# A change to a kernel

A Trainium2 kernel in raw Bass. Each change is traced through the code before it is run; then its result is given, and at the end why.

## The inputs

From the reference program:

~~~python
kernel_name = 'mk_cond_resid_d1_seqx_r2_6301cc'
_drawn_inputs = setup_inputs
def setup_inputs(seed: int=0):
    np.random.seed(seed)
    _w = jnp.asarray
    def _rec_inputs():
        import jax
        import jax.numpy as jnp
        _rk = jax.random.key(seed)
        x = -0.0002928 + 1 * jax.random.normal(jax.random.fold_in(_rk, 1), (8, 512, 512), jnp.float32)
        _lenS = 512 - jax.random.randint(jax.random.fold_in(_rk, 7), (8,), 0, max(1, 512 // 4) + 1, jnp.int32)
        _lenS2 = 512 - jax.random.randint(jax.random.fold_in(_rk, 8), (8,), 0, max(1, 512 // 4) + 1, jnp.int32)
        cond_1024 = 0.0061147 + 1.02565 * jax.random.normal(jax.random.fold_in(_rk, 11), (8, 512), jnp.float32)
        return (x, cond_1024)
    x, cond_1024 = _rec_inputs()
    def _L0_cond_setup():
        import jax, jax.numpy as jnp
        import numpy as np
        D_MODEL = 512
        NUM_HEADS = 16
        HEAD_DIM = D_MODEL // NUM_HEADS
        def _split_heads(t):
            B, S, _ = t.shape
            return t.reshape(B, S, NUM_HEADS, HEAD_DIM).transpose(0, 2, 1, 3)
        key = jax.random.key(seed)
        ks = jax.random.split(key, 8)
        B, S = (4, 512)
        scale = 1.0 / np.sqrt(D_MODEL)
        return {'x': jax.random.normal(ks[0], (B, S, D_MODEL), jnp.float32), 'tokens': jax.random.normal(ks[1], (B, 1, D_MODEL), jnp.float32), 'Wq': jax.random.normal(ks[2], (D_MODEL, D_MODEL), jnp.float32) * scale, 'bq': jnp.zeros((D_MODEL,), jnp.float32), 'Wk': jax.random.normal(ks[3], (D_MODEL, D_MODEL), jnp.float32) * scale, 'bk': jnp.zeros((D_MODEL,), jnp.float32), 'Wv': jax.random.normal(ks[4], (D_MODEL, D_MODEL), jnp.float32) * scale, 'bv': jnp.zeros((D_MODEL,), jnp.float32)}
    _L0_cond_all = _L0_cond_setup()
    _L0_cond_in = {k: v for k, v in _L0_cond_all.items() if k in ('Wq', 'bq', 'Wk', 'bk', 'Wv', 'bv')}
    del _L0_cond_all
    return {'x': x, 'cond_1024': cond_1024, 'L0_cond_Wq': _L0_cond_in['Wq'], 'L0_cond_bq': _L0_cond_in['bq'], 'L0_cond_Wk': _L0_cond_in['Wk'], 'L0_cond_bk': _L0_cond_in['bk'], 'L0_cond_Wv': _L0_cond_in['Wv'], 'L0_cond_bv': _L0_cond_in['bv']}
def setup_inputs(seed=0):
    import zlib
    import numpy as np
    out = dict(_drawn_inputs(seed))
    spreads = {'L0_cond_bq': (0.0, 0.38), 'L0_cond_bk': (0.0, 0.8), 'L0_cond_bv': (0.0, 0.1)}
    factors = {}
    for name, (base, spread) in spreads.items():
        noise = np.random.default_rng([zlib.crc32(name.encode()), seed]).standard_normal(out[name].shape)
        drawn = base * np.exp(spread * noise) if base else spread * noise
        out[name] = jnp.asarray(drawn.astype(out[name].dtype))
    for name, factor in factors.items():
        out[name] = (out[name] * factor).astype(out[name].dtype)
    return out
~~~

## The kernel

This version passes the check below. Parts that the changes do not touch are left out, as marked.

~~~python
from contextlib import ExitStack
import concourse.bass as bass
from concourse import mybir
F32 = mybir.dt.float32
F32R = mybir.dt.float32r
ALU = mybir.AluOpType
ACT = mybir.ActivationFunctionType
AXX = mybir.AxisListType.X
P = 128
B, S, D = 8, 512, 512
H, HD = 16, 32
KC = D // P
G = B * KC
NSLOT = 3
NB = 2
SLOTS = 16
SCALE = float(HD) ** -0.5
FIN = 4
HALF = S // 2
WARM, V_AHEAD, Q_LO_BEHIND, OPENING = 4, 8, 22, 25
FIRST_ORDER = ((0, 0, 6), (1, 0, 3), (0, 6, 12), (1, 3, 12))
FIRST_MAXIMA = (0, 1, 1, 1, 2, 1, 1, 1, 1, 1, 1, 1, 1, 1, 1, 1)
MAX_LEAD = 9
FIRST_PROJ = (1, 2, 3, 3, 3, 3, 3, 2, 2, 2, 2, 2, 2, 2, 2, 2)
PROJ = (1, 1, 2, 2, 3, 3, 3, 3, 3, 3, 3, 2, 2, 2, 2, 1)
VALUES_AT, TOTALS_BEHIND = 1, 1
TURN_AT = 8
V_AT, X_COND_AT, X_AT, Q_HI_AT, K_HI_AT = 6, 2, 4, 10, 16
Q_LO_AT, K_LO_AT = 11, 17
FINISH_AT = (1, 1, 1, 1)
SUMS_AT = (4, 6)
BIAS_AT = 3
EARLY = 7
MAXIMA = ((1, 1, 1, 2, 1, 0, 2, 0, 1, 1, 1, 1, 2, 1, 0, 2),
          (1, 1, 2, 1, 1, 1, 0, 2, 0, 2, 0, 2, 1, 1, 1, 1),
          (1, 2, 2, 2, 0, 2, 0, 2, 0, 1, 1, 2, 1, 1, 1, 1),
          (1, 1, 1, 1, 2, 0, 0, 1, 0, 2, 1, 1, 0, 2, 1, 1),
          (1, 0, 1, 1, 1, 1, 1, 1, 0, 1, 1, 0, 1, 0, 0, 1),
          (1, 1, 0, 1, 1, 1, 0, 1, 1, 1, 0, 0, 0, 0, 0, 0))
LATE = (("q", 28), ("k", 28), ("q", 29), ("k", 29), ("q", 30), ("k", 30), ("q", 31), ("k", 31),
        ("v", 28), ("v", 29), ("v", 30), ("v", 31))
LATE_PROJ = ((1, 0, 3, 4, 4, 3, 3, 3, 0, 4, 1, 2, 3, 1, 2, 4),
             (0, 0, 4, 0, 4, 4, 1, 5, 1, 3, 1, 3, 2, 1, 1, 1),
             (2, 1, 5, 2, 4, 3, 2, 4, 4, 0, 3, 3, 1, 2, 1, 1),
             (1, 0, 1, 2, 4, 1, 5, 3, 1, 3, 2, 1, 2, 3, 1, 1),
             (1, 2, 1, 2, 0, 0, 0, 0, 0, 0, 0, 0, 0, 0, 0, 0))
LATE_HI = ((4, 10), (15, 22), (31, 34), (39, 43))
LATE_LO = ((5, 13), (16, 24), (32, 34), (40, 47))
LATE_V = (50, 57, 67, 69)
END_VALUES_AT = ((5, 13), (15,), (3, 7))
END_TURN_AT = 5
END_SUMS_AT = 11
POOL_ADDS = 2
END_BANKS = ((1, 7, 3), (2, 12, 4))
LAST_EARLY = (0, 1)
LAST_ORDER = (0, 2, 3)
def cond_attention(nc, xT, condT, wqT, wkT, wvT, biasT, outT):
    with ExitStack() as ctx:
        def sb(name, shape, dt=F32):
            return ctx.enter_context(nc.sbuf_tensor(name, shape, dt))
        def sem(name):
            return ctx.enter_context(nc.semaphore(name))
        Qs = sb("Qs", [P, NSLOT, 4, S], F32R)
        Ks = sb("Ks", [P, NSLOT, 4, S], F32R)
        Pt = sb("Pt", [P, KC, 4, S])
        A = sb("A", [P, 4, S])
        room = nc.sbuf_base
        sb("weights", [P, 6, KC, D])
        after = room + 4 * 4 * KC * D
        Wh = nc.alloc_sbuf_tensor_at("Wh", [P, 2, KC, D], F32R, offset=room)
        Wl = nc.alloc_sbuf_tensor_at("Wl", [P, 2, KC, D], F32R, offset=room + 4 * 2 * KC * D)
        Wvh = nc.alloc_sbuf_tensor_at("Wvh", [P, KC, D], F32R, offset=after)
        Wvl = nc.alloc_sbuf_tensor_at("Wvl", [P, KC, D], F32R, offset=after + 4 * KC * D)
        Pt2 = nc.alloc_sbuf_tensor_at("Pt2", [P, KC, 4, S], F32, offset=room)
        A2 = nc.alloc_sbuf_tensor_at("A2", [P, 4, S], F32, offset=after)
        ends = nc.alloc_sbuf_tensor_at("ends", [P, 4, S], F32, offset=after + 4 * KC * D)
        Xh = sb("Xh", [P, 2, KC, S], F32R)
        Xl = sb("Xl", [P, 2, KC, S], F32R)
        V = sb("V", [P, 2, KC, D])
        xr = sb("xr", [P, 2, S])
        hi = sb("hi", [P, 2, S], F32R)
        lo = sb("lo", [P, 2, S], F32R)
        res = sb("res", [P, S])
        rr = sb("rr", [P, S])
        ot = sb("ot", [P, S])
        rc = sb("rc", [P, 16])
        mf = sb("mf", [P, 2, 16])
        mx = sb("mx", [P, 2, 32], F32R)
        mt = sb("mt", [P, 2, 32])
        ones = sb("ones", [P, HD])
        cond = sb("cond", [P, KC, B])
        cT = sb("cT", [P, KC, 32])
        sel = sb("sel", [P, 32])
        part_sums = sb("part_sums", [P, 2, 4, 16])
        bqk = sb("bqk", [P, 3, KC])
        b2 = sb("b2", [P, 2, KC])
        vb = sb("vb", [P, KC, B])
        bank = [ctx.enter_context(nc.psum_tensor(f"bank{i}", [P, 512], F32)) for i in range(8)]
        MXB = bank[0:2]
        STB = bank[2:4]
        OB = bank[4:6]
        RB = bank[6:8]
        d_c = sem("d_c")
        d_b = sem("d_b")
        d_w = [[sem(f"d_w{i}{kc}") for kc in range(KC)] for i in range(3)]
        d_x0 = [sem(f"d_x0{kc}") for kc in range(KC)]
        d_x = [sem(f"d_x{i}") for i in range(2)]
        d_st = [[sem(f"d_st{i}{qk}") for qk in range(2)] for i in range(NSLOT + 1)]
        d_mr = [sem(f"d_mr{i}") for i in range(2)]
        d_ks = sem("d_ks")
        d_res = sem("d_res")
        d_res_last = sem("d_res_last")
        d_out = sem("d_out")
        p_sel = sem("p_sel")
        p_ks = sem("p_ks")
        p_cT = sem("p_cT")
        p_w = sem("p_w")
        p_x = sem("p_x")
        p_mh = sem("p_mh")
        p_ml = sem("p_ml")
        p_a = sem("p_a")
        a_tc = sem("a_tc")
        a_w = sem("a_w")
        a_wv = sem("a_wv")
        a_x = sem("a_x")
        a_xc = sem("a_xc")
        a_hi = sem("a_hi")
        a_v = sem("a_v")
        a_e = sem("a_e")
        v_c = sem("v_c")
        v_z = sem("v_z")
        v_b2 = sem("v_b2")
        v_vb = sem("v_vb")
        v_w = sem("v_w")
        v_x = sem("v_x")
        v_lo = sem("v_lo")
        v_mx = sem("v_mx")
        v_mt = sem("v_mt")
        v_s = sem("v_s")
        v_f = sem("v_f")
        v_a = sem("v_a")
        v_mh = sem("v_mh")
        v_ml = sem("v_ml")
        a_rb = sem("a_rb")
        v_h = sem("v_h")
        p_h = sem("p_h")
        t_tc = sem("t_tc")
        t_vb = sem("t_vb")
        t_pj = sem("t_pj")
        t_vj = sem("t_vj")
        t_mx = sem("t_mx")
        t_st = sem("t_st")
        t_pv = sem("t_pv")
        t_l = sem("t_l")
        wdram = [wqT, wkT, wvT]
        wraw = [Pt[:, 0, :, :], Pt[:, 1, :, :], V[:, 1, :, :]]
        xraw = Pt[:, 3, :, :]
        turns = {}
        AHEAD = {("q", 1): STB[0], ("k", 1): STB[1]}
        def ring_bank(use):
            return AHEAD[use] if use in AHEAD else RB[turns[use] % NB]
        def freed(use):
            kind, g = use
            return {"q": (v_lo, 2 * g + 1), "k": (v_lo, 2 * g + 2), "v": (a_v, g + 1)}[kind]
        def v_bank():
            return ring_bank(("v", G - 1))
        def other_bank():
            return ring_bank(("v", G - 2))
# ... lines 169 to 178 left out
        def st_bank(u):
            return (STB + [v_bank(), MXB[1]])[st_bank_of[u]] if u >= SLOTS * (G - 3) else STB[st_bank_of[u]]
        def o_bank(g):
            return {G - 3: other_bank(), G - 2: OB[1], G - 1: OB[0]}[g] if g >= G - 3 else OB[g % 2]
        def sums_bank(g):
            return MXB[0] if g == G - 2 else o_bank(G - 3)
        def hi_part(qk, g):
            return A[:, qk, :].bitcast(F32R) if g == 1 else hi[:, qk, :]
        def lo_part(qk, g):
            return A[:, 2 + qk, :].bitcast(F32R) if g == 1 else lo[:, qk, :]
        def parts_before(g):
            return {0: None, 1: None, 2: 0}.get(g, g - 1)
        def stack_home(g):
            if g < G - 4:
                return g % NSLOT, g // NSLOT + 1
            return (NSLOT, 1) if g == G - 4 else ((g - 4) % NSLOT, (g - 4) // NSLOT + 2)
        def stack_before(g):
            return g - NSLOT if g < G - 4 else g - 4
        def stack_landed(e, qk, g):
            home, n = stack_home(g)
            e.wait_ge(d_st[home][qk], 16 * (3 * n + (n - 1 if qk == 0 else 0)))
        def stacked(qk, g):
            home, _ = stack_home(g)
            return (Xh, Xl)[qk][:, 0, :, :] if home == NSLOT else (Qs, Ks)[qk][:, home, :, :]
        def maxima_at(t, n):
            return FIRST_MAXIMA[n] if t == 0 else 1 if t < G - EARLY else MAXIMA[t - (G - EARLY)][n] if t < G - 1 else 0
        def exponentials(g):
            return Pt2 if g in (G - 3, G - 1) else Pt
        def added_up(g):
            return {G - 4: V[:, 0, :, :], G - 3: A2[:, :, :], G - 1: V[:, 0, :, :]}.get(g, A[:, :, :])
        def res_rows(g):
            i = g - (G - 4)
            return (hi, lo)[i // 2][:, i % 2, :].bitcast(F32) if i >= 0 else res[:, :]
        def out_rows(g):
            return ends[:, g - (G - 4), :] if g >= G - 4 else ot[:, :]
        def st_unit(g, kc, j):
            return SLOTS * g + 4 * kc + j + 1
        def finished(g, i):
            return FIN * g + i
        def due(t, n, at, ahead, first=0):
            g = t - at // SLOTS + ahead
            return g if n == at % SLOTS and first <= g < G else None
        def projected(t, n, at, late_at):
            for g in (t + 3, t + 2):
                if 3 <= g < G - 4 and SLOTS * (g - 3) + at == SLOTS * t + n:
                    return g
            for g, slot in enumerate(late_at, G - 4):
                if SLOTS * (G - EARLY) + slot == SLOTS * t + n:
                    return g
            return None
        def tensor_program(e):
            order = []
            def take(use):
                if use in AHEAD:
                    return ring_bank(use)
                turns[use] = len(order)
                order.append(use)
                if len(order) > NB:
                    e.wait_ge(*freed(order[-1 - NB]))
                return ring_bank(use)
            def x_wait(b, kc):
                if b == 0:
                    e.wait_ge(v_x, kc + 1)
                else:
                    e.wait_ge(p_x, KC * (b - 1) + kc + 1)
            def project_qk(qk, g, n):
                b, c = divmod(g, KC)
                kc, i = divmod(n, 3)
                use = ("qk"[qk], g)
                if n == 0:
                    take(use)
                if g == 0 and kc > 1:
                    i = (0, 2, 1)[i]
                if b == 0 and kc == 0:
                    weights_wait(qk, c, i)
                if g == 0 and qk == 0 and i < 2:
                    e.wait_ge((a_x, v_x)[i], kc + 1)
                if b >= 1 and c == 0 and qk == 0 and i == 0:
                    x_wait(b, kc)
                w, x = ((Wh, Xh), (Wh, Xl), (Wl, Xh))[i]
                m = e.matmul(ring_bank(use)[:, :], w[:, qk, c, kc * P:(kc + 1) * P], x[:, b % 2, kc, :],
                             start=(n == 0), stop=(n == 11))
                if n == 11:
                    m.then_inc(t_pj, 1)
            def weights_wait(qk, c, i):
                if i == 0:
                    e.wait_ge(a_w, 2 * c + qk + 1)
                elif i == 2 and c < 2:
                    e.wait_ge(v_w, 2 * c + qk + 1)
                elif i == 2:
                    e.wait_ge(p_w, KC + 2 * (c - 2) + qk + 1)
            def warm_up():
                e.wait_ge(v_c, 1)
                for i in range(WARM):
                    e.matmul(MXB[0][:, 0:256], res[:, 0:P], res[:, 0:256], start=True, stop=True)
            def condition():
                e.wait_ge(p_cT, 1)
                for kc in range(KC):
                    e.wait_ge(d_w[2][kc], 16)
                for kc in range(KC):
                    m = e.matmul(OB[1][32 * kc:32 * kc + 32, :], cT[:, kc, :], wraw[2][:, kc, :], start=True, stop=True)
                m.then_inc(t_tc, 1)
            def condition_sum(bk):
                e.wait_ge(p_sel, 5)
                e.wait_ge(a_tc, 1)
                for c in range(KC):
                    for j in range(4):
                        m = e.matmul(bk[32 * j:32 * j + 32, 32 + c * B:32 + (c + 1) * B],
                                     rr[:, c * P + 32 * j:c * P + 32 * j + 32], sel[:, 0:B], start=True, stop=True)
                m.then_inc(t_vb, 1)
            def project_v(g, n):
                b, c = divmod(g, KC)
                kc, i = divmod(n, 3)
                use = ("v", g)
                if n == 0:
                    take(use)
                if i == 0 and g == 0:
                    e.wait_ge(p_w, kc + 1)
                if i == 0 and c == 0:
                    x_wait(b, kc)
                x, w = ((Xh, Wvh), (Xl, Wvh), (Xh, Wvl))[i]
                m = e.matmul(ring_bank(use)[:, :], x[:, b % 2, kc, c * P:(c + 1) * P], w[:, kc, :],
                             start=(n == 0), stop=(n == 11))
                if n == 11:
                    m.then_inc(t_vj, 1)
            def project(kind, g, n):
                if kind == "v":
                    project_v(g, n)
                else:
                    project_qk("qk".index(kind), g, n)
            def maxima(u, total=None):
                g, m = divmod(u, SLOTS)
                qc, j = divmod(m, 4)
                q, k = stacked(0, g), stacked(1, g)
                if u >= 2:
                    e.wait_ge(v_mx, u - 1)
                if total is not None:
                    e.wait_ge(v_f, finished(total, 1))
                if m == 0:
                    stack_landed(e, 0, g)
                    stack_landed(e, 1, g)
                    if g < NSLOT:
                        e.wait_ge(p_ks, g + 1)
                        e.wait_ge(v_z, g + 1)
                    if g == G - 4:
                        e.wait_ge(d_ks, 48)
                e.matmul(MXB[u % 2][:, :], q[:, j, qc * P:(qc + 1) * P], k[:, j, :],
                         start=True, stop=True).then_inc(t_mx, 1)
            def scores(g, n):
                kc, j = divmod(n, 4)
                q, k = stacked(0, g), stacked(1, g)
                if n == 0:
                    e.wait_ge(d_mr[g % 2], 64 * (g // 2 + 1))
                u = SLOTS * g + n
                if st_bank_before[u] >= 0:
                    e.wait_ge(a_e, st_bank_before[u] + 1)
                elif u < 2:
                    e.wait_ge(v_lo, 3 + u)
                elif st_bank_of[u] == 2:
                    e.wait_ge(a_v, G)
                else:
                    e.wait_ge(v_mx, SLOTS * G)
                e.matmul(st_bank(u)[:, :], k[:, j, kc * P:(kc + 1) * P], q[:, j, :],
                         start=True, stop=True).then_inc(t_st, 1)
            def values(g, chunks):
                b, c = divmod(g, KC)
                if 0 in chunks:
                    if g == G - 3:
                        e.wait_ge(v_ml, 1)
                    elif g >= G - 2:
                        e.wait_ge(v_f, finished(g - 3, FIN))
                    elif g >= 2:
                        e.wait_ge(v_f, finished(g - 2, FIN))
                if g == 1 and 0 in chunks:
                    e.wait_ge(v_vb, 1)
                for kc in chunks:
                    if c == 0:
                        e.wait_ge(a_v, KC * b + kc + 1)
                    e.wait_ge(a_e, st_unit(g, kc, 3))
                    for j in range(4):
                        h = 4 * c + j
                        m = e.matmul(o_bank(g)[32 * j:32 * j + 32, :], V[:, b % 2, kc, h * HD:(h + 1) * HD],
                                     exponentials(g)[:, kc, j, :], start=(kc == 0), stop=(kc == KC - 1))
                    m.then_inc(t_pv, 1)
            def totals(g, bk):
                e.wait_ge(v_s, 2 * (g + 1))
                for j in range(4):
                    m = e.matmul(bk[32 * j:32 * j + 32, 0:16], sel[:, :], part_sums[:, g % 2, j, :],
                                 start=True, stop=True)
                m.then_inc(t_l, 1)
            def end_totals(g):
                e.wait_ge(v_mx, SLOTS * G)
                e.wait_ge(v_f, finished(g - 1, 1))
                totals(g, MXB[0])
            def last_sums(g, parts):
                for kc in parts:
                    if kc == 0:
                        if g == G - 1:
                            e.wait_ge(v_f, finished(G - 3, FIN))
                            e.wait_ge(v_a, 1)
                        else:
                            e.wait_ge(v_f, finished(G - 3, 1))
                            e.wait_ge(p_a, 3 * g + POOL_ADDS)
                    else:
# ... lines 383 to 387 left out
                if KC - 1 in parts:
                    m.then_inc(t_l, 1)
            warm_up()
            for qk, n0, n1 in FIRST_ORDER:
                for n in range(n0, n1):
                    project_qk(qk, 0, n)
            for qk in (0, 1):
                for n in range(12):
                    project_qk(qk, 1, n)
            condition()
            first = [(k, g, n) for k, g in (("v", 0), ("v", 1), ("v", 2), ("q", 2), ("k", 2)) for n in range(12)]
            for k, g, n in first[:V_AHEAD]:
                project(k, g, n)
            done = V_AHEAD
            for u in range(OPENING):
                maxima(u)
                for k, g, n in first[done:done + 2]:
                    project(k, g, n)
                done += 2
            for k, g, n in first[done:]:
                project(k, g, n)
            u, held = OPENING, None
            for t in range(G):
                i = t - (G - 3)
                if t < G - EARLY:
                    work = [(k, t + 3, n) for k in "vqk" for n in range(12)]
                    done = 0
                elif t == G - EARLY:
                    work = [(k, g, n) for k, g in LATE for n in range(12)]
                    done = 0
                for n in range(SLOTS):
                    scores(t, n)
                    count = 0
                    if t < G - EARLY:
                        count = (PROJ if t else FIRST_PROJ)[n]
                    elif t < G - 2:
                        count = LATE_PROJ[t - (G - EARLY)][n]
                    todo = work[done:done + count]
                    done += len(todo)
                    for m in range(maxima_at(t, n)):
                        if m > 0:
                            for k, g, p in todo[:1]:
                                project(k, g, p)
                            todo = todo[1:]
                        maxima(u, held)
                        u, held = u + 1, None
                    for k, g, p in todo:
                        project(k, g, p)
                    if i < 0 and n == VALUES_AT and t >= 1:
                        values(t - 1, range(TOTALS_BEHIND))
                        if t >= 2:
                            e.wait_ge(v_mx, u - 1)
                            totals(t - 2, MXB[u % 2])
                            held = t - 2
                        values(t - 1, range(TOTALS_BEHIND, KC))
                        if t == 1:
                            condition_sum(OB[1])
                    elif i < 0:
                        pass
                    elif i == 0 and n == END_VALUES_AT[i][0]:
                        values(t - 1, (0, 1, 2, 3) if len(END_VALUES_AT[i]) == 1 else (0, 1))
                    elif n == END_VALUES_AT[i][0]:
                        values(t - 1, (0,))
                        end_totals(t - 3)
                        values(t - 1, (1, 2, 3) if len(END_VALUES_AT[i]) == 1 else (1,))
                    elif n in END_VALUES_AT[i] and t < G - 1:
                        values(t - 1, (2, 3))
                    elif n in END_VALUES_AT[i]:
                        values(t - 1, (2,))
                        end_totals(G - 3)
                        values(t - 1, (3,))
                    if t == G - 1 and n == END_SUMS_AT:
                        values(G - 1, LAST_EARLY)
                        last_sums(G - 2, (0,) + tuple(range(POOL_ADDS + 1, KC)))
            last_sums(G - 1, LAST_ORDER)
            values(G - 1, tuple(range(len(LAST_EARLY), KC)))
        def scalar_program(e):
            def w_hi(qk, c):
                e.wait_ge(d_w[qk][c], 16)
                e.activation(Wh[:, qk, c, :], wraw[qk][:, c, :], ACT.Copy).then_inc(a_w, 1)
            def wv_hi(kc):
                e.wait_ge(d_w[2][kc], 16)
                e.activation(Wvh[:, kc, :], wraw[2][:, kc, :], ACT.Copy).then_inc(a_wv, 1)
            def x0_hi(kc):
                e.wait_ge(d_x0[kc], 16)
                e.activation(Xh[:, 0, kc, :], xraw[:, kc, :], ACT.Identity, bias=cond[:, kc, 0:1]).then_inc(a_x, 1)
            def x_cond(b, kc):
                n = KC * (b - 1) + kc
                x = xr[:, n % 2, :]
                e.wait_ge(d_x[n % 2], 16 * (n // 2 + 1))
                e.activation(x, x, ACT.Identity, bias=cond[:, kc, b:b + 1]).then_inc(a_xc, 1)
            def x_hi(b, kc):
                n = KC * (b - 1) + kc
                e.wait_ge(a_xc, n + 1)
                if b >= 2 and kc == 0:
                    e.wait_ge(t_pj, 2 * KC * (b - 1))
                    e.wait_ge(t_vj, KC * (b - 1))
                e.activation(Xh[:, b % 2, kc, :], xr[:, n % 2, :], ACT.Copy).then_inc(a_x, 1)
            def copy_part():
                e.wait_ge(t_tc, 1)
                e.activation(rr[:, :], OB[1][:, :], ACT.Copy).then_inc(a_tc, 1)
            def qk_hi(qk, g):
                b, c = divmod(g, KC)
                e.wait_ge(t_pj, 2 * g + qk + 1)
                if qk == 0 and g == 0:
                    e.wait_ge(v_b2, 1)
                if (before := parts_before(g)) is not None:
                    stack_landed(e, qk, before)
                e.activation(hi_part(qk, g), ring_bank(("qk"[qk], g))[:, :], ACT.Identity,
                             bias=b2[:, qk, c:c + 1]).then_inc(a_hi, 1)
            def v_copy(g):
                b, c = divmod(g, KC)
                e.wait_ge(t_vj, g + 1)
                if b >= 2 and c == 0:
                    e.wait_ge(t_pv, KC * KC * (b - 1))
                e.activation(V[:, b % 2, c, :], ring_bank(("v", g))[:, :], ACT.Copy).then_inc(a_v, 1)
            def exps(g, n):
                kc, j = divmod(n, 4)
                u = SLOTS * g + n
                if n == 0 and g == G - 3:
                    e.wait_ge(t_pj, 2 * G)
                elif j == 0 and g >= 1 and g != G - 3:
                    before = g - 1 if g < G - 3 else g - 2
                    e.wait_ge(t_pv, KC * before + kc + 1)
# ... lines 512 to 517 left out
            e.wait_ge(v_c, 1)
            e.activation(rc[:, :], res[:, 0:16], ACT.Copy)
            e.wait_ge(d_c, 16)
            x0_hi(0)
# ... lines 522 to 554 left out
            for t in range(G):
                for n in range(SLOTS):
                    exps(t, n)
                    if (g := projected(t, n, V_AT, LATE_V)) is not None:
                        v_copy(g)
                    if (g := due(t, n, X_COND_AT, 3, 3)) is not None and g + KC < G:
                        x_cond(g // KC + 1, g % KC)
                    if (g := due(t, n, X_AT, 3, 3)) is not None and g + KC < G:
                        x_hi(g // KC + 1, g % KC)
                    if (g := projected(t, n, Q_HI_AT, [at[0] for at in LATE_HI])) is not None:
                        qk_hi(0, g)
                    if (g := projected(t, n, K_HI_AT, [at[1] for at in LATE_HI])) is not None:
                        qk_hi(1, g)
            g = G - 1
# ... lines 569 to 574 left out
        def vector_program(e):
            def w_lo(qk, c):
                e.wait_ge(a_w, 2 * c + qk + 1)
                e.tensor_tensor(Wl[:, qk, c, :], wraw[qk][:, c, :], Wh[:, qk, c, :].bitcast(F32),
                                ALU.subtract).then_inc(v_w, 1)
            def x0_lo(kc):
                e.wait_ge(a_x, kc + 1)
                e.scalar_tensor_tensor(Xl[:, 0, kc, :], xraw[:, kc, :], cond[:, kc, 0:1], Xh[:, 0, kc, :].bitcast(F32),
                                       ALU.add, ALU.subtract).then_inc(v_x, 1)
            def no_maxima(sl):
                e.memset(Qs[96:128, sl, :, :].bitcast(F32), 0.0).then_inc(v_z, 1)
            def value_bias(bk):
                e.wait_ge(t_vb, 1)
                e.tensor_tensor(vb[:, :, :], bqk[:, 2, :].unsqueeze(2).to_broadcast([P, KC, B]),
                                bk[:, 32:32 + KC * B].rearrange("p (c b) -> p c b", b=B), ALU.subtract).then_inc(v_vb, 1)
            def qk_lo(qk, g):
                b, c = divmod(g, KC)
                if qk == 0 and g == 0:
                    e.wait_ge(v_b2, 1)
                e.wait_ge(a_hi, 2 * g + qk + 1)
                if (before := parts_before(g)) is not None:
                    stack_landed(e, qk, before)
                e.scalar_tensor_tensor(lo_part(qk, g), ring_bank(("qk"[qk], g))[:, :], b2[:, qk, c:c + 1],
                                       hi_part(qk, g).bitcast(F32), ALU.add, ALU.subtract).then_inc(v_lo, 1)
            def row_maxima(u):
                g, m = divmod(u, SLOTS)
                qc, j = divmod(m, 4)
                if m == 0 and g >= 2:
                    e.wait_ge(p_ml, g - 1)
                if m == 0 and g == G - 1:
                    e.wait_ge(a_v, G - 1)
                to = other_bank() if g == G - 1 else mf[:, g % 2, :]
                e.wait_ge(t_mx, u + 1)
                e.reduce_max(to[:, 4 * j + qc:4 * j + qc + 1], MXB[u % 2][:, :], AXX).then_inc(v_mx, 1)
            def last_parts():
                e.wait_ge(v_mx, SLOTS * G)
                e.wait_ge(v_mt, G - 2)
                m, g = other_bank()[:, 0:16], G - 1
                e.tensor_copy(mx[:, g % 2, 0:16], m).then_inc(v_mh, 1)
                e.wait_ge(v_mh, 1)
                e.tensor_tensor(mx[:, g % 2, 16:32], m, mx[:, g % 2, 0:16].bitcast(F32),
                                ALU.subtract).then_inc(v_ml, 1)
            def maxima_turned(g):
                if g < G - 1:
                    e.wait_ge(p_ml, g + 1)
                else:
                    e.wait_ge(v_ml, 1)
                if g >= 2:
                    e.wait_ge(d_mr[g % 2], 64 * (g // 2))
                e.transpose(mt[:, g % 2, :], mx[:, g % 2, :].bitcast(F32)).then_inc(v_mt, 1)
            def key_sums(g, i):
                if i == 0:
                    e.wait_ge(p_a, 3 * (g + 1))
                    if g >= 2:
                        e.wait_ge(t_l, g - 1)
                e.tensor_reduce(part_sums[:, g % 2, 2 * i:2 * i + 2, :].rearrange("p j n -> p (j n)"),
                                added_up(g)[:, 2 * i:2 * i + 2, :].rearrange("p j (n i) -> p (j n) i", i=32), AXX, ALU.add,
                                apply_transpose=True).then_inc(v_s, 1)
            def sums_inverted(g, bk):
                e.wait_ge(t_l, g + 1)
                if g >= 1:
                    e.wait_ge(v_f, finished(g - 1, FIN))
                e.reciprocal(rc[:, :], bk[:, 0:16]).then_inc(v_f, 1)
            def last_sums_inverted(g):
                e.wait_ge(t_l, g + 1)
                e.wait_ge(v_f, finished(g - 1, FIN))
                e.transpose(rr[:, :], sums_bank(g)[:, :]).then_inc(v_s, 1)
                e.wait_ge(v_s, g + G - 1)
                e.reciprocal(rc[:, :], rr[:, :].rearrange("p (n i) -> p n i", i=32)[:, :, 0]).then_inc(v_f, 1)
            def add_first():
                e.wait_ge(v_s, 2 * (G - 3))
                e.wait_ge(a_e, st_unit(G - 1, 1, 3))
                e.tensor_tensor(added_up(G - 1), Pt2[:, 0, :, :], Pt2[:, 1, :, :], ALU.add).then_inc(v_a, 1)
            def inverse_turned(g):
                e.wait_ge(v_f, finished(g, 1))
                e.transpose(rr[:, :].rearrange("p (n i) -> p n i", i=32),
                            rc[:, :].unsqueeze(2).to_broadcast([P, 16, 32])).then_inc(v_f, 1)
            def normalised(g):
                O = o_bank(g)
                e.wait_ge(v_f, finished(g, 2))
                e.wait_ge(t_pv, KC * (g + 1))
                e.tensor_tensor(O[:, :], O[:, :], rr[:, :], ALU.mult).then_inc(v_f, 1)
            def added(g):
                O = o_bank(g)
                b, c = divmod(g, KC)
                e.wait_ge(v_f, finished(g, 3))
                if g == 0:
                    e.wait_ge(v_vb, 1)
# ... lines 663 to 668 left out
                e.scalar_tensor_tensor(out_rows(g), O[:, :], vb[:, c, b:b + 1], res_rows(g),
                                       ALU.add, ALU.add).then_inc(v_f, 1)
            def last_finished():
                g = G - 1
                O, out = o_bank(g), out_rows(g)
                b, c = divmod(g, KC)
                e.wait_ge(v_f, finished(g, 2))
                e.wait_ge(t_pv, KC * (g + 1))
                e.tensor_tensor(out[:, 0:HALF], O[:, 0:HALF], rr[:, 0:HALF], ALU.mult).then_inc(v_h, 1)
                e.tensor_tensor(O[:, HALF:S], O[:, HALF:S], rr[:, HALF:S], ALU.mult).then_inc(v_f, 1)
                e.wait_ge(v_f, finished(g, 3))
                e.wait_ge(d_res_last, 64)
                e.scalar_tensor_tensor(out[:, HALF:S], O[:, HALF:S], vb[:, c, b:b + 1], res_rows(g)[:, HALF:S],
                                       ALU.add, ALU.add).then_inc(v_f, 1)
            e.memset(res[:, 0:256], 0.0).then_inc(v_c, 1)
            e.memset(cT[:, :, :], 0.0).then_inc(v_c, 1)
# ... lines 685 to 693 left out
            e.wait_ge(d_b, 16)
            e.tensor_tensor(b2[:, :, :], bqk[:, 0:2, :], bqk[:, 0:2, :], ALU.add).then_inc(v_b2, 1)
            w_lo(0, 1)
            qk_lo(0, 0)
# ... lines 698 to 702 left out
            qk_lo(1, 1)
            for u in range(OPENING):
                row_maxima(u)
                if u == SLOTS + 3:
                    maxima_turned(0)
                if u == Q_LO_BEHIND:
                    qk_lo(0, 2)
            qk_lo(1, 2)
            u = OPENING
            for t in range(G - 1):
                for n in range(SLOTS):
                    if (t, n) == (1, BIAS_AT):
                        value_bias(OB[1])
                    for _ in range(maxima_at(t, n)):
                        row_maxima(u)
                        u += 1
                    if t < G - 2 and (g := due(t, n, TURN_AT if t < G - 3 else END_TURN_AT, 1, 1)) is not None:
                        maxima_turned(g)
                    if (g := projected(t, n, Q_LO_AT, [at[0] for at in LATE_LO])) is not None:
                        qk_lo(0, g)
                    if t < G - 3 and (g := due(t, n, FINISH_AT[0], -2)) is not None:
                        sums_inverted(g, MXB[u % 2])
                    if t < G - 3 and (g := due(t, n, FINISH_AT[1], -2)) is not None:
                        inverse_turned(g)
                    if t < G - 3 and (g := due(t, n, FINISH_AT[2], -2)) is not None:
                        normalised(g)
                    if t < G - 3 and (g := due(t, n, FINISH_AT[3], -2)) is not None:
                        added(g)
                    if (g := projected(t, n, K_LO_AT, [at[1] for at in LATE_LO])) is not None:
                        qk_lo(1, g)
                    if t < G - 3 and (g := due(t, n, SUMS_AT[0], -1)) is not None:
                        key_sums(g, 0)
                    if t < G - 3 and (g := due(t, n, SUMS_AT[1], -1)) is not None:
                        key_sums(g, 1)
            def finish(g):
                sums_inverted(g, MXB[0])
                inverse_turned(g)
                normalised(g)
                added(g)
            last_parts()
            maxima_turned(G - 1)
            key_sums(G - 4, 0)
            key_sums(G - 4, 1)
            finish(G - 5)
            key_sums(G - 3, 0)
            key_sums(G - 3, 1)
            finish(G - 4)
            finish(G - 3)
            add_first()
            last_sums_inverted(G - 2)
            inverse_turned(G - 2)
            normalised(G - 2)
# ... lines 755 to 758 left out
        def pool_program(e):
            def w_lo(c):
                for qk in (0, 1):
                    e.wait_ge(a_w, 2 * c + qk + 1)
                    e.tensor_tensor(Wl[:, qk, c, :], wraw[qk][:, c, :], Wh[:, qk, c, :].bitcast(F32),
                                    ALU.subtract).then_inc(p_w, 1)
            def x_lo(b, kc):
                n = KC * (b - 1) + kc
                e.wait_ge(a_x, KC + n + 1)
                e.tensor_tensor(Xl[:, b % 2, kc, :], xr[:, n % 2, :], Xh[:, b % 2, kc, :].bitcast(F32),
                                ALU.subtract).then_inc(p_x, 1)
            def parts(g):
                e.wait_ge(v_mx, SLOTS * (g + 1))
                if g >= 2:
                    e.wait_ge(v_mt, g - 1)
                e.tensor_copy(mx[:, g % 2, 0:16], mf[:, g % 2, :]).then_inc(p_mh, 1)
                e.wait_ge(p_mh, g + 1)
                e.tensor_tensor(mx[:, g % 2, 16:32], mf[:, g % 2, :], mx[:, g % 2, 0:16].bitcast(F32),
                                ALU.subtract).then_inc(p_ml, 1)
            def add(g, kc):
                if kc == 1 and g == 0:
                    for qk in (0, 1):
                        e.wait_ge(d_st[1][qk], 16 * 3)
                if kc == 1 and g == G - 4:
                    e.wait_ge(t_pv, KC * (G - KC))
                elif kc == 1 and g == G - 3:
                    e.wait_ge(t_vj, G)
                elif kc == 1 and g == G - 2:
                    e.wait_ge(v_s, 2 * (G - 4))
                elif kc == 1 and g >= 1:
                    e.wait_ge(v_s, 2 * g)
                if kc > 1:
                    e.wait_ge(p_a, 3 * g + kc - 1)
                e.wait_ge(a_e, st_unit(g, kc, 3))
                sums, ex = added_up(g), exponentials(g)
                e.tensor_tensor(sums, ex[:, 0, :, :] if kc == 1 else sums, ex[:, kc, :, :], ALU.add).then_inc(p_a, 1)
            e.memset(sel[:, :], 0.0).then_inc(p_sel, 1)
            for j in range(4):
# ... lines 797 to 816 left out
            for t in range(G - 3):
                if t >= 1:
                    add(t - 1, 3)
                b, kc = divmod(t + 3, KC)
                if b + 1 < B:
                    x_lo(b + 1, kc)
                parts(t + 1)
                add(t, 1)
                add(t, 2)
            parts(G - 2)
            add(G - 4, 3)
            add(G - 3, 1)
            add(G - 3, 2)
            add(G - 3, 3)
            for kc in range(1, POOL_ADDS + 1):
                add(G - 2, kc)
            half = out_rows(G - 1)[:, 0:HALF]
            e.wait_ge(a_rb, 1)
            e.wait_ge(v_h, 1)
            e.tensor_tensor(half, half, res_rows(G - 1)[:, 0:HALF], ALU.add).then_inc(p_h, 1)
        def sync_program(e):
            def w(i, n):
                e.dma_start(wraw[i][:, n, :], wdram[i][n]).then_inc(d_w[i][n], 16)
            def load_x0(kc):
                e.dma_start(xraw[:, kc, :], xT[0, kc * P:(kc + 1) * P, :]).then_inc(d_x0[kc], 16)
            def stack(qk, g):
                sl, _ = stack_home(g)
                dst = stacked(qk, g)
                if g >= NSLOT and g != G - 4 and qk == 0:
                    e.wait_ge(t_st, SLOTS * (stack_before(g) + 1))
                if g >= NSLOT and g != G - 4 and qk == 0:
                    e.dma_start(dst[96:98, :, :].bitcast(F32),
                                dst[98:100, :, :].bitcast(F32)).then_inc(d_st[sl][qk], 16)
                e.wait_ge(a_hi, 2 * g + qk + 1)
                for r in ((0, 1), (0, 2))[qk]:
                    e.dma_start(dst[r:96:3, :, :].bitcast(F32),
                                hi_part(qk, g).bitcast(F32)).then_inc(d_st[sl][qk], 16)
                e.wait_ge(v_lo, 2 * g + qk + 1)
                r = (2, 1)[qk]
                e.dma_start(dst[r:96:3, :, :].bitcast(F32),
                            lo_part(qk, g).bitcast(F32)).then_inc(d_st[sl][qk], 16)
            def maxima_rows(g):
                if g >= NSLOT and g != G - 4:
                    e.wait_ge(t_st, SLOTS * (stack_before(g) + 1))
                e.wait_ge(v_mt, g + 1)
                rows = stacked(0, g)[96:98, :, :].rearrange("h j (q a i) -> h (j q) a i", a=4, i=32)
                for a in range(4 if g > 0 else 2):
                    e.dma_start(rows[:, :, a, :].bitcast(F32),
                                mt[32 * a:32 * a + 32, g % 2, :]).then_inc(d_mr[g % 2], 16)
            def load_x(b, kc):
                n = KC * (b - 1) + kc
                if n >= 2:
                    e.wait_ge(p_x, n - 1)
                e.dma_start(xr[:, n % 2, :], xT[b, kc * P:(kc + 1) * P, :]).then_inc(d_x[n % 2], 16)
            def load_res(g):
                b, c = divmod(g, KC)
                if g >= G - 4:
                    for qk in (0, 1):
                        stack_landed(e, qk, G - 1)
                elif g >= 1:
                    e.wait_ge(v_f, finished(g - 1, FIN))
                e.dma_start(res_rows(g), xT[b, c * P:(c + 1) * P, :]).then_inc(d_res if g < G - 4 else d_res_last, 16)
            def store(g):
                b, c = divmod(g, KC)
                e.wait_ge(v_f, finished(g, FIN))
                e.dma_start(outT[b, c * P:(c + 1) * P, :], out_rows(g)).then_inc(d_out, 16)
            load_x0(0)
            w(0, 0)
            load_x0(1)
            w(1, 0)
            load_x0(2)
            load_x0(3)
            e.dma_start(bqk[:, :, :], biasT).then_inc(d_b, 16)
            w(0, 1)
            w(1, 1)
            for n in range(KC):
                w(2, n)
            stack(0, 0)
            stack(1, 0)
            w(0, 2)
# ... lines 897 to 902 left out
            w(1, 3)
            load_x(1, 2)
            load_x(1, 3)
            maxima_rows(0)
            stack(0, 2)
            stack(1, 2)
            for t in range(G - 3):
                b, kc = divmod(t + 3, KC)
                if b + 1 < B and t >= 1:
                    load_x(b + 1, kc)
                if t >= 2:
                    load_res(t - 2)
                if 1 <= t <= G - EARLY:
                    stack(0, t + 2)
                    stack(1, t + 2)
                if t >= 2:
                    store(t - 2)
                if t == G - EARLY:
                    e.wait_ge(t_pj, 2 * (G - KC))
                    e.wait_ge(t_vj, G - KC)
                    e.dma_start(Xl[96:128, 0, :, :].bitcast(F32), Ks[96:128, 0, :, :].bitcast(F32)).then_inc(d_ks, 16)
                    e.dma_start(Xh[98:128, 0, :, :].bitcast(F32), Qs[98:128, 0, :, :].bitcast(F32)).then_inc(d_ks, 16)
                    e.dma_start(Xh[96:98, 0, :, :].bitcast(F32), Qs[98:100, 0, :, :].bitcast(F32)).then_inc(d_ks, 16)
                if t >= G - EARLY:
                    stack(0, t + 3)
                    if t > G - EARLY:
                        stack(1, t + 3)
                maxima_rows(t + 1)
                if t == G - EARLY:
                    stack(1, t + 3)
            load_res(G - 5)
            maxima_rows(G - 2)
            for g in range(G - 4, G):
                load_res(g)
            maxima_rows(G - 1)
# ... lines 938 to 940 left out
            b, c = divmod(g, KC)
            e.wait_ge(v_f, finished(g, FIN))
            e.dma_start(outT[b, c * P:(c + 1) * P, HALF:S], out_rows(g)[:, HALF:S]).then_inc(d_out, 16)
            e.wait_ge(d_out, 16 * (G + 1))
        block = ctx.enter_context(nc.Block())
        @block.tensor
        def _(e):
            tensor_program(e)
        @block.scalar
        def _(e):
            scalar_program(e)
        @block.vector
        def _(e):
            vector_program(e)
        @block.gpsimd
        def _(e):
            pool_program(e)
        @block.sync
        def _(e):
            sync_program(e)
def kernel(x, cond_1024, L0_cond_Wq, L0_cond_bq, L0_cond_Wk, L0_cond_bk, L0_cond_Wv, L0_cond_bv):
    import numpy as np
    import concourse.bacc as bacc
    from concourse.bass_utils import run_bass_kernel_spmd
    def rows(a):
        return np.ascontiguousarray(np.asarray(a))
    def heads_inner(a):
        a = np.asarray(a)
        return a.reshape(KC, 4, HD, -1).transpose(0, 2, 1, 3).reshape(a.shape)
    def chunks(a):
        return a.reshape(KC, P, KC, P).transpose(2, 1, 0, 3).reshape(KC, P, D)
    biases = [heads_inner(L0_cond_bq), heads_inner(L0_cond_bk), np.asarray(L0_cond_bv)]
    arrays = {
        "xT": rows(np.asarray(x).transpose(0, 2, 1)),
        "condT": rows(np.asarray(cond_1024).T.reshape(KC, P, B).transpose(1, 0, 2)),
        "wqT": rows(chunks(heads_inner(L0_cond_Wq).T)),
        "wkT": rows(chunks(heads_inner(L0_cond_Wk).T)),
        "wvT": rows(np.asarray(L0_cond_Wv).T.reshape(KC, P, D)),
        "biasT": rows(np.stack([np.asarray(v).reshape(KC, P).T for v in biases], axis=1)),
    }
    nc = bacc.Bacc("TRN2", target_bir_lowering=False, num_devices=1)
    args = [nc.dram_tensor(n, a.shape, mybir.dt.from_np(a.dtype), kind="ExternalInput").ap()
            for n, a in arrays.items()]
    out = nc.dram_tensor("outT", (B, D, S), F32, kind="ExternalOutput").ap()
    cond_attention(nc, *args, out)
    r = run_bass_kernel_spmd(nc, [arrays], core_ids=[0])
    return np.ascontiguousarray(r.results[0]["outT"].transpose(0, 2, 1))
~~~

## The check

Each version is built for the chip and then run in the instruction-level simulator with its race detector on. The run must end, and the outputs must be finite and agree with the reference within bounds. A version can fail by a data race, a semaphore race, a deadlock, NaN or inf, wrong values, a read of memory that it has not written, or a refusal by the build. The simulator fills memory that was never written with NaN and refuses most reads of bytes that still belong to an earlier tile.

## Change 1, to the kernel above

~~~diff
--- before.py
+++ after.py
@@ -23,12 +23,13 @@
 MAX_LEAD = 9
 FIRST_PROJ = (1, 2, 3, 3, 3, 3, 3, 2, 2, 2, 2, 2, 2, 2, 2, 2)
 PROJ = (1, 1, 2, 2, 3, 3, 3, 3, 3, 3, 3, 2, 2, 2, 2, 1)
-VALUES_AT, TOTALS_BEHIND = 1, 1
+VALUES_AT = 1
 TURN_AT = 8
 V_AT, X_COND_AT, X_AT, Q_HI_AT, K_HI_AT = 6, 2, 4, 10, 16
 Q_LO_AT, K_LO_AT = 11, 17
 FINISH_AT = (1, 1, 1, 1)
 SUMS_AT = (4, 6)
+JOINED_AT = 13
 BIAS_AT = 3
 EARLY = 7
 MAXIMA = ((1, 1, 1, 2, 1, 0, 2, 0, 1, 1, 1, 1, 2, 1, 0, 2),
@@ -85,6 +86,7 @@
         ot = sb("ot", [P, S])
         rc = sb("rc", [P, 16])
         mf = sb("mf", [P, 2, 16])
+        joined = sb("joined", [P, 2, 16])
         mx = sb("mx", [P, 2, 32], F32R)
         mt = sb("mt", [P, 2, 32])
         ones = sb("ones", [P, HD])
@@ -92,6 +94,7 @@
         cT = sb("cT", [P, KC, 32])
         sel = sb("sel", [P, 32])
         part_sums = sb("part_sums", [P, 2, 4, 16])
+        quarters = sb("quarters", [P, 2, 4, 16])
         bqk = sb("bqk", [P, 3, KC])
         b2 = sb("b2", [P, 2, KC])
         vb = sb("vb", [P, KC, B])
@@ -108,6 +111,7 @@
         d_st = [[sem(f"d_st{i}{qk}") for qk in range(2)] for i in range(NSLOT + 1)]
         d_mr = [sem(f"d_mr{i}") for i in range(2)]
         d_ks = sem("d_ks")
+        d_qr = [sem(f"d_qr{i}") for i in range(2)]
         d_res = sem("d_res")
         d_res_last = sem("d_res_last")
         d_out = sem("d_out")
@@ -137,6 +141,7 @@
         v_mx = sem("v_mx")
         v_mt = sem("v_mt")
         v_s = sem("v_s")
+        v_j = sem("v_j")
         v_f = sem("v_f")
         v_a = sem("v_a")
         v_mh = sem("v_mh")
@@ -211,6 +216,10 @@
             return (hi, lo)[i // 2][:, i % 2, :].bitcast(F32) if i >= 0 else res[:, :]
         def out_rows(g):
             return ends[:, g - (G - 4), :] if g >= G - 4 else ot[:, :]
+        def totalled(g):
+            return g - (G - 5) + 1
+        def quarters_landed(e, g):
+            e.wait_ge(d_qr[g % 2], 16 * (g // 2 + 1))
         def st_unit(g, kc, j):
             return SLOTS * g + 4 * kc + j + 1
         def finished(g, i):
@@ -306,14 +315,12 @@
                     project_v(g, n)
                 else:
                     project_qk("qk".index(kind), g, n)
-            def maxima(u, total=None):
+            def maxima(u):
                 g, m = divmod(u, SLOTS)
                 qc, j = divmod(m, 4)
                 q, k = stacked(0, g), stacked(1, g)
                 if u >= 2:
                     e.wait_ge(v_mx, u - 1)
-                if total is not None:
-                    e.wait_ge(v_f, finished(total, 1))
                 if m == 0:
                     stack_landed(e, 0, g)
                     stack_landed(e, 1, g)
@@ -406,7 +413,7 @@
                 done += 2
             for k, g, n in first[done:]:
                 project(k, g, n)
-            u, held = OPENING, None
+            u = OPENING
             for t in range(G):
                 i = t - (G - 3)
                 if t < G - EARLY:
@@ -429,17 +436,12 @@
                             for k, g, p in todo[:1]:
                                 project(k, g, p)
                             todo = todo[1:]
-                        maxima(u, held)
-                        u, held = u + 1, None
+                        maxima(u)
+                        u += 1
                     for k, g, p in todo:
                         project(k, g, p)
                     if i < 0 and n == VALUES_AT and t >= 1:
-                        values(t - 1, range(TOTALS_BEHIND))
-                        if t >= 2:
-                            e.wait_ge(v_mx, u - 1)
-                            totals(t - 2, MXB[u % 2])
-                            held = t - 2
-                        values(t - 1, range(TOTALS_BEHIND, KC))
+                        values(t - 1, range(KC))
                         if t == 1:
                             condition_sum(OB[1])
                     elif i < 0:
@@ -625,18 +627,30 @@
             def key_sums(g, i):
                 if i == 0:
                     e.wait_ge(p_a, 3 * (g + 1))
-                    if g >= 2:
-                        e.wait_ge(t_l, g - 1)
+                    if g >= G - 3:
+                        e.wait_ge(t_l, totalled(g - 2))
+                    elif g >= 2:
+                        quarters_landed(e, g - 2)
                 e.tensor_reduce(part_sums[:, g % 2, 2 * i:2 * i + 2, :].rearrange("p j n -> p (j n)"),
                                 added_up(g)[:, 2 * i:2 * i + 2, :].rearrange("p j (n i) -> p (j n) i", i=32), AXX, ALU.add,
                                 apply_transpose=True).then_inc(v_s, 1)
-            def sums_inverted(g, bk):
-                e.wait_ge(t_l, g + 1)
+            def quarters_joined(g):
+                quarters_landed(e, g)
+                if g >= 2:
+                    e.wait_ge(v_f, finished(g - 2, 1))
+                e.tensor_reduce(joined[:, g % 2, :], quarters[:, g % 2, :, :].rearrange("p a n -> p n a"), AXX,
+                                ALU.add).then_inc(v_j, 1)
+            def joined_inverted(g):
+                e.wait_ge(v_j, g + 1)
                 if g >= 1:
                     e.wait_ge(v_f, finished(g - 1, FIN))
+                e.reciprocal(rc[:, :], joined[:, g % 2, :]).then_inc(v_f, 1)
+            def sums_inverted(g, bk):
+                e.wait_ge(t_l, totalled(g))
+                e.wait_ge(v_f, finished(g - 1, FIN))
                 e.reciprocal(rc[:, :], bk[:, 0:16]).then_inc(v_f, 1)
             def last_sums_inverted(g):
-                e.wait_ge(t_l, g + 1)
+                e.wait_ge(t_l, totalled(g))
                 e.wait_ge(v_f, finished(g - 1, FIN))
                 e.transpose(rr[:, :], sums_bank(g)[:, :]).then_inc(v_s, 1)
                 e.wait_ge(v_s, g + G - 1)
@@ -721,7 +735,7 @@
                     if (g := projected(t, n, Q_LO_AT, [at[0] for at in LATE_LO])) is not None:
                         qk_lo(0, g)
                     if t < G - 3 and (g := due(t, n, FINISH_AT[0], -2)) is not None:
-                        sums_inverted(g, MXB[u % 2])
+                        joined_inverted(g)
                     if t < G - 3 and (g := due(t, n, FINISH_AT[1], -2)) is not None:
                         inverse_turned(g)
                     if t < G - 3 and (g := due(t, n, FINISH_AT[2], -2)) is not None:
@@ -734,6 +748,8 @@
                         key_sums(g, 0)
                     if t < G - 3 and (g := due(t, n, SUMS_AT[1], -1)) is not None:
                         key_sums(g, 1)
+                    if t < G - 3 and (g := due(t, n, JOINED_AT, -1)) is not None and g < G - 5:
+                        quarters_joined(g)
             def finish(g):
                 sums_inverted(g, MXB[0])
                 inverse_turned(g)
@@ -876,6 +892,12 @@
                 elif g >= 1:
                     e.wait_ge(v_f, finished(g - 1, FIN))
                 e.dma_start(res_rows(g), xT[b, c * P:(c + 1) * P, :]).then_inc(d_res if g < G - 4 else d_res_last, 16)
+            def quarters_side_by_side(g):
+                if g >= 2:
+                    e.wait_ge(v_j, g - 1)
+                e.wait_ge(v_s, 2 * (g + 1))
+                e.dma_start(quarters[:, g % 2, :, :].rearrange("(j q) a n -> q j a n", q=32),
+                            part_sums[:, g % 2, :, :].rearrange("(a q) j n -> q j a n", q=32)).then_inc(d_qr[g % 2], 16)
             def store(g):
                 b, c = divmod(g, KC)
                 e.wait_ge(v_f, finished(g, FIN))
@@ -917,6 +939,8 @@
                     stack(1, t + 2)
                 if t >= 2:
                     store(t - 2)
+                if 1 <= t < G - 4:
+                    quarters_side_by_side(t - 1)
                 if t == G - EARLY:
                     e.wait_ge(t_pj, 2 * (G - KC))
                     e.wait_ge(t_vj, G - KC)
~~~

### Trace

1. The hunks, in order.
- Constants: `TOTALS_BEHIND` goes, `JOINED_AT = 13` comes.
- Buffers: `joined` [P,2,16] and `quarters` [P,2,4,16], both F32 in SBUF.
- Semaphores: `d_qr[0..1]` and `v_j`.
- Helpers: `totalled(g)` = g-26 and `quarters_landed`.
- Tensor: `maxima` loses its `total` wait. The main loop loses `totals(t - 2, MXB[u % 2])`, `e.wait_ge(v_mx, u - 1)` and `held`.
- Vector: `key_sums` gets new guards on `part_sums`. `quarters_joined` and `joined_inverted` are new. `sums_inverted` and `last_sums_inverted` count `t_l` through `totalled`.
- Vector loop: `joined_inverted` replaces `sums_inverted`, and `quarters_joined` runs at n=13.
- Sync: `quarters_side_by_side`, one DMA from `part_sums` to `quarters`, for `1 <= t < G - 4`.

2. Space. The large tensors are Qs and Ks 49152 B, Pt 32768, A 8192, weights 49152, Xh, Xl and V 49152, xr, hi and lo 12288, and res, rr and ot 6144, giving 206848. The small ones add 2320, giving 209168. The new ones add 128 + 512, giving 209808. The Trainium skill's SBUF page leaves about 208 KiB = 212992 B, so roughly 3 KiB stays free.

3. Does the count of `t_l` agree with `totalled`? G = 32. The totals still issued are t=30: `end_totals(27)`; t=31: `end_totals(28)` at n=3 and `end_totals(29)` at n=7; then `last_sums(30)` and `last_sums(31)`. The increments are therefore 1 to 5 for g = 27 to 31. `totalled(27)` = 1, `totalled(30)` = 4, `totalled(31)` = 5. The t=29 branch (i=0) issues only values. The counts agree.

4. Removed waits on MXB. In trips 2 to 28 no total is written into MXB any more, so the `v_f` wait of `held` protected only that bank use. `maxima` keeps `e.wait_ge(v_mx, u - 1)`. The first remaining total there, `end_totals(27)`, waits for `v_mx` 512 and `finished(26, 1)`. `end_totals(28)` waits for `finished(27, 1)`, the reciprocal that read the bank. These closures are complete.

5. Is `part_sums` overwritten while the DMA reads it? `key_sums(g)` runs at t=g+1, n=4 for g=0..27, and after the loop for 28 and 29. g=2 waits for `d_qr[0]` >= 16 (DMA 0). g=15 waits for `d_qr[1]` >= 16*7 (DMA 13, the seventh odd one). g=28 waits for `d_qr[0]` >= 224 (DMA 26, the fourteenth even one). DMAs exist for g=0..26. g=29 waits for `t_l` >= 1, after totals(27) has read slot 1. The reader waits `v_s` >= 2(g+1), both halves written. Slots 0 and 1 are guarded on both sides.

6. `quarters` and `joined` reuse. DMA g waits for `v_j` >= g-1, meaning join g-2 is finished. Join g waits for `finished(g - 2, 1)`, the reciprocal that read the same `joined` slot. `joined_inverted(g)` at t=g+2, n=1 waits for `v_j` >= g+1. Joins run for g=0..26 and inversions for g=0..26. DMA 2 cannot increment `d_qr[0]` before join 0 has passed its wait, because DMA 2 waits for `v_j` >= 1. Each even or odd stream has one DMA in flight.

7. Can vector at n=13 of trip t and sync wait on each other? Before `quarters_side_by_side(t-1)`, sync needs `load_x` (while `b + 1 < B`), `load_res`, `stack(0,t+2)`, `stack(1,t+2)` and `store(t-2)`. Vector delivers `qk_lo(0,t+2)` at trip t-1, n=11, `added(t-2)` at trip t, n=1, and `qk_lo(1,t+2)` at trip t, n=1 (K_LO_AT 17). All come before n=13. `stack(0,t+2)` needs `t_st` >= 16t, the scores of trip t-1, whose maxima vector has already consumed. `maxima_rows(t+1)` of the previous trip needs the turn at n=8 of that trip.
Late trips: sync reaches trip 26 after `stack(1,28)`, ready at slot 10 of trip 25. It reaches trip 27 after `stack(1,29)`, ready at slot 22, which is trip 26, n=6. `quarters_side_by_side(26)` precedes `stack(0,30)`. No cycle in the printed waits.

8. Arithmetic intended. The old total put the sum over a of `part_sums[32a+q, j, n]` at partition 32j+q, assuming `sel` (fill partly left out) selects row q of each quadrant. The new copy wants `quarters[32j+q, a, n] = part_sums[32a+q, j, n]`, then the sum over a by `"p a n -> p n a"` with AXX. As index algebra this is the same total. The question is whether the DMA operands express it.

9. The DMA's operands. Each row of either tensor holds 2*4*16 = 128 elements.
- Source `"(a q) j n -> q j a n"`: [128,32], [16,4], [32*128,4], [1,16].
- Destination `"(j q) a n -> q j a n"`: [128,32], [32*128,4], [16,4], [1,16].

In both, a dimension after the first steps 32 whole partitions. The Trainium skill's DMA page says such an SBUF-side pattern builds and runs but mis-addresses: the partition comes from dim 0 only, and later steps are applied inside that partition's row. Its exemption is a destination walked through a shape register, and this is a plain `dma_start`.

10. Do the unchanged DMAs use the same form? `maxima_rows` keeps h as dim 0, splits only the free dimension, and takes `mt[32 * a:32 * a + 32, ...]` in separate DMAs for each a. `stack` steps `dst[r:96:3, :, :]` in dim 0 only, against a plain [128,512] source. Neither puts a partition step in a later dimension, so neither shows that step 9's form works.

11. Follow DMA 0 under that rule. Dim 0 reaches partitions 0..31 only. A step of 4096 elements is 16384 B along the same partition. `part_sums` begins near byte 208300 by the printed order, counted from the kernel's first tensor: a=1 lands near 224700 and a=2 near 241000, both past the about 208 KiB that the kernel's tensors can use. The source leaves the backed bytes. On the destination, j=1..3 likewise leave `quarters`, so partitions 32..127 of `quarters` receive no write from anywhere.

12. First reader. `quarters_joined(0)` at t=1, n=13 reads `quarters[:, 0, :, :]` on all 128 partitions. Nothing memsets `quarters` in the printed lines, and a new name would be needed in an added line; the diff adds none. So either the DMA itself goes out of bounds or the join reads unwritten bytes. If the accesses were instead resolved by flat indexing, all 128 partitions would be filled and step 8 would hold; the skill rules that reading out for the chip.

13. Remaining operands. The join is a VectorE reduce from SBUF to SBUF of shape [P,16,4] to [P,16], and the reciprocal reads `joined[:, g % 2, :]` as [P,16]. Both are ordinary forms. The values order in trips 1 to 28 is only joined into `range(KC)`, with `condition_sum(OB[1])` still after it at t=1.

14. Weighing. Semaphore counts, buffer reuse, queue order and space all close. The one fault is the partition step in later dimensions of the new DMA on both sides, met at the first transfer, t=1, on every schedule. The forecast is an out-of-bounds access or a read of unwritten `quarters`. The residual doubt is that the simulator may resolve the pattern flatly, in which case the version would give correct totals.

Verdict before the run: it reads memory that it has not written, or goes out of bounds (chance of passing: 42 in 100).

### Result

The version was refused by the build.

~~~text
AssertionError: Cannot rearrange SBTensorHandle or PSumTensorHandle across different partitions
  line 982, in cond_attention: @block.sync
  line 984, in _: sync_program(e)
  line 943, in sync_program: quarters_side_by_side(t - 1)
  line 899, in quarters_side_by_side: e.dma_start(quarters[:, g % 2, :, :].rearrange("(j q) a n -> q j a n", q=32),
~~~

## Trying a fix

Step 9 already found this fault: `"(j q) a n -> q j a n"` in `quarters_side_by_side` moves 32-partition blocks into a later dimension. The build refuses it at line 899 instead of letting it mis-address. The source's `"(a q) j n -> q j a n"` repeats the slip.

~~~diff
--- before.py
+++ after.py
@@ -220,5 +220,5 @@
             return g - (G - 5) + 1
         def quarters_landed(e, g):
-            e.wait_ge(d_qr[g % 2], 16 * (g // 2 + 1))
+            e.wait_ge(d_qr[g % 2], 16 * 16 * (g // 2 + 1))
         def st_unit(g, kc, j):
             return SLOTS * g + 4 * kc + j + 1
@@ -897,6 +897,8 @@
                     e.wait_ge(v_j, g - 1)
                 e.wait_ge(v_s, 2 * (g + 1))
-                e.dma_start(quarters[:, g % 2, :, :].rearrange("(j q) a n -> q j a n", q=32),
-                            part_sums[:, g % 2, :, :].rearrange("(a q) j n -> q j a n", q=32)).then_inc(d_qr[g % 2], 16)
+                for j in range(4):
+                    for a in range(4):
+                        e.dma_start(quarters[32 * j:32 * j + 32, g % 2, a, :],
+                                    part_sums[32 * a:32 * a + 32, g % 2, j, :]).then_inc(d_qr[g % 2], 16)
             def store(g):
                 b, c = divmod(g, KC)
~~~

Sixteen copies of [32,16] fill all 128 partitions of `quarters`, and each operand keeps its partitions in dim 0. Each group adds 256 to `d_qr`, so `quarters_landed` waits for all sixteen; group 26 brings the even count to 3584. The next group of that parity follows `key_sums`, which has passed that wait. Space is unchanged. The remaining risks are the larger count, a left-out fill of `sel` that is not plain ones, and a fault that the refusal hid. Chance of passing: 80 in 100.

The patched version passed the check.

The run confirms that slices whose partitions stay in dim 0 are accepted, and that `quarters` then yields totals within the check's bounds; the patched version was not run on a chip. The patch cures the fault for the check and keeps the change's removal of `totals` from trips 2 to 28. It gives up the single transfer for sixteen, with no wait between them. The forecast's doubt about `sel` was a guess at left-out lines.

## Why change 1 failed

The deciding rule is the builder's, shown by its message: `rearrange` may not move partitions of an SBUF or PSUM handle into a later dim. The source of the DMA splits its partitions in the same way.

The SBUF page of the Trainium skill gives the related rule that partitions come from dim 0 alone. Its DMA page says that such a pattern builds and runs but mis-addresses; for this form the builder is stricter.

Before the change no DMA moved `part_sums` in the printed lines: the matmuls with `sel` in `totals` summed its partition groups.

On a chip. The build refuses this version, so no program exists and nothing reaches a chip.

The trace in hindsight. Step 9 found the right lines and the right property, then took "builds and runs" from the DMA page as settling the build. Whether `rearrange` accepts the split was never asked. Step 10 had the contrast at hand: `maxima_rows` regroups only free dims and issues one DMA per `mt[32 * a:32 * a + 32, g % 2, :]`. The patched version takes that form. Steps 11, 12 and 14 followed addresses of a program that was never built. The index algebra of step 8 held: the patched version copies by it and passes.

Smaller errors. Step 7 took the slots for `stack(1,28)` and `stack(1,29)` from `LATE_HI` (10 and 22). `stack` also waits on `v_lo`, so `LATE_LO` applies: 13, and 24, which is trip 26, n=8. Both still precede `quarters_joined` in their trip, so its conclusion stands. Step 11's start of `part_sums`, counted from the kernel's first tensor, is 208576 by the printed order, not 208300.

To carry over. When a change calls `rearrange` on an SBUF or PSUM tensor, check whether it splits the partition dim. On a raw Bass SBUF or PSUM handle, as here, the builder refuses a split that moves partitions into a later dim, even though the DMA page describes such an access pattern as one that builds.
